# Attention phase: softmax denominators moved off the per-chunk matmuls, with the layer-norm, RMS and projection steps re-spaced and buffer depths rebalanced

A Trainium2 kernel in Tile, reviewed for correctness before it was run.

## The reference

~~~python
import numpy as np
import jax
import jax.numpy as jnp
def _softmax(x, axis=-1):
    return jax.nn.softmax(x, axis=axis)
def _gelu(x):
    return jax.nn.gelu(x, approximate=True)
def _silu(x):
    return jax.nn.silu(x)
def _sigmoid(x):
    return jax.nn.sigmoid(x)
def _layernorm(x, axis=-1, eps=1e-05):
    m = jnp.mean(x, axis=axis, keepdims=True)
    v = jnp.var(x, axis=axis, keepdims=True)
    return (x - m) / jnp.sqrt(v + eps)
def _scatter_add(tgt, idx, src, axis=0):
    return tgt.at[idx].add(src)
def _segment_sum(src, seg, n):
    return jax.ops.segment_sum(src, seg, n)
kernel_name = 'mk_seq_preln_d1_jaxref_r2_746ca2'
def setup_inputs(seed: int=0):
    np.random.seed(seed)
    _w = jnp.asarray
    def _L0_attn_setup():
        import jax, jax.numpy as jnp
        import numpy as np
        B, S, E, H = (2, 1024, 512, 16)
        HD = E // H
        LAMBDA_INIT = 0.8
        EPS = 1e-06
        key = jax.random.key(seed)
        ks = jax.random.split(key, 8)
        return {'x': jax.random.normal(ks[0], (B, S, E), dtype=jnp.float32), 'w_qkv': jax.random.normal(ks[1], (E, 3 * E), dtype=jnp.float32) * E ** (-0.5), 'wo': jax.random.normal(ks[2], (E, E), dtype=jnp.float32) * E ** (-0.5), 'lambda_q1': jax.random.normal(ks[3], (HD,), dtype=jnp.float32) * 0.1, 'lambda_q2': jax.random.normal(ks[4], (HD,), dtype=jnp.float32) * 0.1, 'lambda_k1': jax.random.normal(ks[5], (HD,), dtype=jnp.float32) * 0.1, 'lambda_k2': jax.random.normal(ks[6], (HD,), dtype=jnp.float32) * 0.1, 'norm_w': jnp.ones((H, HD), dtype=jnp.float32)}
    _L0_attn_in = _L0_attn_setup()
    def _L0_ffn_setup():
        import jax, jax.numpy as jnp
        import numpy as np
        def _bitlinear(x, w_latent):
            scale = jax.lax.stop_gradient(jnp.clip(jnp.mean(jnp.abs(w_latent), axis=1, keepdims=True), 1e-05, None))
            tern = jnp.clip(jnp.round(w_latent / scale), -1.0, 1.0)
            w = w_latent + jax.lax.stop_gradient(tern - w_latent)
            return x @ (w * scale).T
        key = jax.random.key(seed)
        ks = jax.random.split(key, 6)
        dim, hidden, rank = (512, 2048, 16)
        B, S = (4, 2048)
        x = jax.random.normal(ks[0], (B, S, dim), dtype=jnp.float32)
        w_fc = 0.02 * jax.random.normal(ks[1], (hidden, dim), dtype=jnp.float32)
        w_proj = 0.02 * jax.random.normal(ks[2], (dim, hidden), dtype=jnp.float32)
        u = 0.02 * jax.random.normal(ks[3], (hidden, rank), dtype=jnp.float32)
        v = 0.02 * jax.random.normal(ks[4], (rank, dim), dtype=jnp.float32)
        fast_b = jax.random.normal(ks[5], (rank, rank), dtype=jnp.float32)
        gate = jnp.float32(0.05)
        return {'x': x, 'fast_b': fast_b, 'w_fc': w_fc, 'w_proj': w_proj, 'u': u, 'v': v, 'gate': gate}
    _L0_ffn_in = _L0_ffn_setup()
    _d = {'L0_attn_x': _L0_attn_in['x'], 'L0_attn_w_qkv': _L0_attn_in['w_qkv'], 'L0_attn_wo': _L0_attn_in['wo'], 'L0_attn_lambda_q1': _L0_attn_in['lambda_q1'], 'L0_attn_lambda_q2': _L0_attn_in['lambda_q2'], 'L0_attn_lambda_k1': _L0_attn_in['lambda_k1'], 'L0_attn_lambda_k2': _L0_attn_in['lambda_k2'], 'L0_attn_norm_w': _L0_attn_in['norm_w'], 'L0_ffn_fast_b': _L0_ffn_in['fast_b'], 'L0_ffn_w_fc': _L0_ffn_in['w_fc'], 'L0_ffn_w_proj': _L0_ffn_in['w_proj'], 'L0_ffn_u': _L0_ffn_in['u'], 'L0_ffn_v': _L0_ffn_in['v'], 'L0_ffn_gate': _L0_ffn_in['gate']}
    _x0 = _d['L0_attn_x']
    _d['L0_attn_x'] = jax.random.normal(jax.random.fold_in(jax.random.key(seed), 1), (8, 1024, 512), dtype=_x0.dtype)
    del _x0
    return _d
def reference(L0_attn_x, L0_attn_w_qkv, L0_attn_wo, L0_attn_lambda_q1, L0_attn_lambda_q2, L0_attn_lambda_k1, L0_attn_lambda_k2, L0_attn_norm_w, L0_ffn_fast_b, L0_ffn_w_fc, L0_ffn_w_proj, L0_ffn_u, L0_ffn_v, L0_ffn_gate):
    def _L0_attn_ref(x, w_qkv, wo, lambda_q1, lambda_q2, lambda_k1, lambda_k2, norm_w):
        import jax, jax.numpy as jnp
        import numpy as np
        B, S, E, H = (2, 1024, 512, 16)
        HD = E // H
        LAMBDA_INIT = 0.8
        EPS = 1e-06
        b, s, e = x.shape
        qkv = x @ w_qkv
        q, k, v = jnp.split(qkv, 3, axis=-1)
        def to_heads(t):
            return t.reshape(b, s, H, HD).transpose(0, 2, 1, 3)
        q, k, v = (to_heads(q), to_heads(k), to_heads(v))
        q1, q2 = jnp.split(q, 2, axis=-1)
        k1, k2 = jnp.split(k, 2, axis=-1)
        scale = 1.0 / jnp.sqrt(jnp.asarray(HD, dtype=x.dtype))
        a1 = jax.nn.softmax(jnp.einsum('bhsd,bhtd->bhst', q1, k1) * scale, axis=-1)
        a2 = jax.nn.softmax(jnp.einsum('bhsd,bhtd->bhst', q2, k2) * scale, axis=-1)
        lam = jnp.exp(jnp.dot(lambda_q1, lambda_k1)) - jnp.exp(jnp.dot(lambda_q2, lambda_k2)) + LAMBDA_INIT
        a = a1 - lam * a2
        out = jnp.einsum('bhst,bhtd->bhsd', a, v)
        rms = jnp.sqrt(jnp.mean(out * out, axis=-1, keepdims=True) + EPS)
        out_n = out / rms * norm_w[None, :, None, :] * (1.0 - LAMBDA_INIT)
        out_cat = out_n.reshape(b, H * s, HD)
        out_final = out_cat.transpose(0, 2, 1).reshape(b, s, e)
        return out_final @ wo
    def _L0_ffn_ref(x, fast_b, w_fc, w_proj, u, v, gate):
        import jax, jax.numpy as jnp
        import numpy as np
        def _bitlinear(x, w_latent):
            scale = jax.lax.stop_gradient(jnp.clip(jnp.mean(jnp.abs(w_latent), axis=1, keepdims=True), 1e-05, None))
            tern = jnp.clip(jnp.round(w_latent / scale), -1.0, 1.0)
            w = w_latent + jax.lax.stop_gradient(tern - w_latent)
            return x @ (w * scale).T
        h = _bitlinear(x, w_fc) + gate * (x @ v.T @ fast_b.T @ u.T)
        r = jnp.maximum(h, 0.0)
        return _bitlinear(r * r, w_proj)
    x = L0_attn_x
    x = x + _L0_attn_ref(_layernorm(x, axis=-1), L0_attn_w_qkv, L0_attn_wo, L0_attn_lambda_q1, L0_attn_lambda_q2, L0_attn_lambda_k1, L0_attn_lambda_k2, L0_attn_norm_w)
    x = x + _L0_ffn_ref(_layernorm(x, axis=-1), L0_ffn_fast_b, L0_ffn_w_fc, L0_ffn_w_proj, L0_ffn_u, L0_ffn_v, L0_ffn_gate)
    return x
_drawn_inputs = setup_inputs
def setup_inputs(seed=0):
    import zlib
    import numpy as np
    out = dict(_drawn_inputs(seed))
    spreads = {'L0_attn_norm_w': (1.0, 0.2)}
    factors = {'L0_attn_lambda_q1': 2.892,
     'L0_attn_lambda_k1': 5.667,
     'L0_attn_lambda_k2': 3.179,
     'L0_ffn_fast_b': 8.0,
     'L0_ffn_u': 8.0,
     'L0_ffn_v': 8.0}
    for name, (base, spread) in spreads.items():
        noise = np.random.default_rng([zlib.crc32(name.encode()), seed]).standard_normal(out[name].shape)
        drawn = base * np.exp(spread * noise) if base else spread * noise
        out[name] = jnp.asarray(drawn.astype(out[name].dtype))
    for name, factor in factors.items():
        out[name] = (out[name] * factor).astype(out[name].dtype)
    return out
~~~

## The kernel before

This version passed the check below.

~~~python
from contextlib import ExitStack
import concourse.bass as bass
import concourse.tile as tile
from concourse import mybir
from concourse.masks import make_identity
from concourse._compat import with_exitstack
F32 = mybir.dt.float32
F32R = mybir.dt.float32r
AF = mybir.ActivationFunctionType
ALU = mybir.AluOpType
AX = mybir.AxisListType
ET = mybir.EngineType
PSUM = bass.MemoryType.PSUM
DRAM = bass.MemoryType.DRAM
P = 128
LN_EPS = 1e-5
RMS_EPS = 1e-6
LAMBDA_INIT = 0.8
@with_exitstack
def attention_phase(ctx, tc, consts, x, w_qkv, wo, lq1, lq2, lk1, lk2, norm_w, x1_dram, dpool):
    nc = tc.nc
    B, S, E = x.shape
    H, HD = norm_w.shape
    KC = E // P
    NS = S // P
    NHP = H // 2
    HS = S // 2
    SCALE = float(HD) ** -0.5
    ident, neg_half = consts
    wpool = ctx.enter_context(tc.tile_pool(name="a_w", bufs=1))
    wqk = wpool.tile([P, KC, 2 * E], F32, name="wqk")
    wv = wpool.tile([P, KC, E], F32, name="wv")
    wo_sb = wpool.tile([P, KC, E], F32, name="wo_sb")
    nw = wpool.tile([P, NHP, 2, 2, HD], F32, name="nw")
    nlam = wpool.tile([P, 1], F32, name="nlam")
    ones = wpool.tile([P, HD], F32, name="ones")
    nc.gpsimd.memset(ones, 1.0)
    one2 = wpool.tile([P, P], F32R, name="one2")
    nms = [wpool.tile([P, HS], F32R, name=f"nms{i}") for i in range(3)]
    for t in (one2, *nms):
        nc.gpsimd.memset(t.bitcast(F32), 0.0)
    for sm in range(2):
        nc.gpsimd.memset(one2[64 * sm : 64 * sm + 2, :].bitcast(F32), 1.0)
    wsrc = w_qkv.rearrange("(kc p) n -> p kc n", p=P)
    nc.sync.dma_start(wqk, wsrc[:, :, : 2 * E])
    with tc.tile_pool(name="a_stage", bufs=1) as stage:
        lam_in = stage.tile([P, 4, HD], F32, name="lam_in")
        for i, src in enumerate((lq1, lq2, lk1, lk2)):
            nc.sync.dma_start(lam_in[:, i, :], src.partition_broadcast(P))
        lam_pr = stage.tile([P, 2, HD], F32, name="lam_pr")
        nc.vector.tensor_mul(lam_pr, lam_in[:, 0:2, :], lam_in[:, 2:4, :])
        lam_s = stage.tile([P, 2], F32, name="lam_s")
        nc.vector.tensor_reduce(lam_s, lam_pr, AX.X, ALU.add)
        lam_e = stage.tile([P, 2], F32, name="lam_e")
        nc.scalar.activation(lam_e, lam_s, AF.Exp)
        nc.vector.tensor_sub(nlam, lam_e[:, 1:2], lam_e[:, 0:1])
        nc.vector.tensor_scalar_add(nlam, nlam, -LAMBDA_INIT)
        nw_in = stage.tile([P, NHP, 2, HD], F32, name="nw_in")
        nc.sync.dma_start(
            nw_in.rearrange("p a h d -> p (a h d)"),
            norm_w.rearrange("h d -> (h d)").partition_broadcast(P),
        )
        for sh in range(2):
            nc.vector.tensor_scalar_mul(nw[:, :, :, sh, :], nw_in, 1.0 - LAMBDA_INIT)
    nc.sync.dma_start(wv, wsrc[:, :, 2 * E :])
    nc.sync.dma_start(wo_sb, wo.rearrange("(kc p) n -> p kc n", p=P))
    p_x = ctx.enter_context(tc.tile_pool(name="a_x", bufs=2))
    p_hT = ctx.enter_context(tc.tile_pool(name="a_hT", bufs=1))
    p_v = ctx.enter_context(tc.tile_pool(name="a_v", bufs=2))
    p_pc = ctx.enter_context(tc.tile_pool(name="a_pc", bufs=3))
    p_tk = ctx.enter_context(tc.tile_pool(name="a_tk", bufs=4))
    p_tq = ctx.enter_context(tc.tile_pool(name="a_tq", bufs=5))
    p_e = ctx.enter_context(tc.tile_pool(name="a_e", bufs=6))
    p_o = ctx.enter_context(tc.tile_pool(name="a_o", bufs=2))
    p_s = ctx.enter_context(tc.tile_pool(name="a_s", bufs=4))
    p_y = ctx.enter_context(tc.tile_pool(name="a_y", bufs=1))
    ps_mx = ctx.enter_context(tc.tile_pool(name="a_ps_mx", bufs=3, space=PSUM))
    ps_1 = ctx.enter_context(tc.tile_pool(name="a_ps_1", bufs=4, space=PSUM))
    ps_acc = ctx.enter_context(tc.tile_pool(name="a_ps_acc", bufs=1, space=PSUM))
    hT_of, v_of, qk_of, og_of = {}, {}, {}, {}
    def one_bank():
        return ps_1.tile([P, 512], F32, tag="one", name="one")
    def begin_batch(b):
        hT_of[b] = p_hT.tile([P, KC, S], F32, tag="hT", name="hT")
        v_of[b] = p_v.tile([P, NS, E], F32, tag="v", name="v")
        qk_of[b] = dpool.tile([2, E, 4, S], F32, tag="qk", name="qk", bufs=2)
    def norm_tile(b, t):
        xs = p_x.tile([P, E], F32, tag="x", name="xs")
        nc.sync.dma_start(xs, x[b, t * P : (t + 1) * P])
        bs = p_s.tile([P, 6], F32, tag="bs", name="bs")
        mv = p_s.tile([P, 2], F32, tag="mv", name="mv")
        nc.vector.bn_stats(bs, xs)
        nc.vector.bn_aggr(mv, bs)
        rs = p_s.tile([P, 1], F32, tag="rs", name="rs")
        nc.gpsimd.tensor_scalar(rs, mv[:, 1:2], LN_EPS, 1.0, ALU.add, ALU.mult)
        nc.gpsimd.tensor_tensor(rs, rs, neg_half[:, 0:1], ALU.pow)
        nc.vector.tensor_scalar(xs, xs, mv[:, 0:1], rs, ALU.subtract, ALU.mult)
        return xs
    def turn_tile(b, t, xs):
        tr = one_bank()
        for kc in range(KC):
            nc.tensor.transpose(tr[:, kc * P : (kc + 1) * P], xs[:, kc * P : (kc + 1) * P], ident)
        return lambda: nc.scalar.copy(
            hT_of[b][:, :, t * P : (t + 1) * P], tr.rearrange("p (k t) -> p k t", k=KC)
        )
    def value_tile(b, c):
        pv = one_bank()
        for kc in range(KC):
            nc.tensor.matmul(
                pv, hT_of[b][:, kc, c * P : (c + 1) * P], wv[:, kc, :],
                start=(kc == 0), stop=(kc == KC - 1),
            )
        return lambda: nc.scalar.copy(v_of[b][:, c, :], pv)
    def project(b, which, blk, half):
        ps = one_bank()
        c0 = which * E + blk * P
        tok = slice(half * HS, half * HS + HS)
        for kc in range(KC):
            nc.tensor.matmul(
                ps, wqk[:, kc, c0 : c0 + P], hT_of[b][:, kc, tok],
                start=(kc == 0), stop=(kc == KC - 1),
            )
        def post():
            by = SCALE if which == 0 else 1.0
            pc = p_pc.tile([P, 2, HS], F32R, tag="pc", name="pc")
            nc.scalar.activation(pc[:, 0, :], ps, AF.Copy, scale=by)
            nc.vector.scalar_tensor_tensor(
                pc[:, 1, :], ps, by, pc[:, 0, :].bitcast(F32), ALU.mult, ALU.subtract
            )
            dst = qk_of[b][which, blk * P : (blk + 1) * P, :, tok]
            for i in range(2):
                four = dst[:, i::2, :] if which == 0 else dst[:, 2 * i : 2 * i + 2, :]
                nc.sync.dma_start(four, pc.bitcast(F32))
        return post
    tk_of, tq_of = {}, {}
    def stack(b, which, h):
        return qk_of[b][which, h * HD : (h + 1) * HD].rearrange("r i t -> (r i) t")
    def load_keys(g):
        tk_of[g] = p_tk.tile([P, S], F32R, tag="tk", name="tk")
        nc.sync.dma_start(tk_of[g].bitcast(F32), stack(g // H, 1, g % H))
    def load_queries(u):
        b, h = divmod(u // 2, H)
        cols = slice((u % 2) * HS, (u % 2) * HS + HS)
        tq_of[u] = p_tq.tile([P, HS], F32R, tag="tq", name="tq")
        nc.sync.dma_start(tq_of[u].bitcast(F32), stack(b, 0, h)[:, cols])
    nm_of, mt_of = {}, {}
    def max_scores(u, i):
        c, kh = divmod(i, 2)
        if i == 0:
            nm_of[u] = p_s.tile([P, 2, 2, 4], F32, tag="nm", name="nm", bufs=2)
        mx = [ps_mx.tile([P, 512], F32, tag="mx", name="mx") for _ in range(2)]
        for sm in range(2):
            rows = slice(64 * sm, 64 * sm + 64)
            nc.tensor.matmul(
                mx[sm], tq_of[u][rows, c * P : (c + 1) * P],
                tk_of[u // 2][rows, kh * 512 : kh * 512 + 512], start=True, stop=True,
            )
        def post():
            for sm in range(2):
                nc.vector.tensor_reduce(
                    nm_of[u][:, kh, sm, c : c + 1], mx[sm], AX.X, ALU.max, negate=True
                )
            if i == 7:
                nm = nm_of[u]
                nc.vector.tensor_tensor(nm[:, 0], nm[:, 0], nm[:, 1], ALU.min)
        return post
    def max_turn(u):
        nm = nm_of.pop(u)
        tr = one_bank()
        nc.tensor.transpose(tr[0:8, 0:P], nm[:, 0].rearrange("p s c -> p (s c)"), ident)
        def post():
            mt = p_s.tile([8, 2, P], F32R, tag="mt", name="mt", bufs=2)
            nc.vector.tensor_copy(mt[:, 0, :], tr[0:8, 0:P])
            nc.vector.tensor_sub(mt[:, 1, :], tr[0:8, 0:P], mt[:, 0, :].bitcast(F32))
            md = dpool.tile([2, 4, 2, P], F32, tag="md", name="md", bufs=4)
            nc.sync.dma_start(md.rearrange("s c a t -> (s c) a t"), mt.bitcast(F32))
            for sm in range(2):
                nc.sync.dma_start(
                    nms[u % 3][64 * sm : 64 * sm + 2].bitcast(F32)
                    .rearrange("a (c t) -> a c t", c=4),
                    md[sm].rearrange("c a t -> a c t"),
                )
        return post
    e_of, acc_of, avs_of = {}, {}, {}
    def exp_scores(u, kc):
        e = p_e.tile([P, 2, HS], F32, tag="e", name="e")
        st = [one_bank() for _ in range(2)]
        for w, m, cols in (
            (one2, nms[u % 3], slice(0, P)),
            (tk_of[u // 2], tq_of[u], slice(kc * P, (kc + 1) * P)),
        ):
            for sm in range(2):
                rows = slice(64 * sm, 64 * sm + 64)
                nc.tensor.matmul(
                    st[sm], w[rows, cols], m[rows, :], start=(w is one2), stop=(w is not one2)
                )
        for sm in range(2):
            nc.scalar.activation(e[:, sm, :], st[sm], AF.Exp)
        e_of[u, kc] = e
    def values(u, kc):
        b, h = divmod(u // 2, H)
        if kc == 0:
            acc_of[u] = ps_acc.tile([P, HS], F32, tag="acc", name="acc")
        acc, e = acc_of[u], e_of.pop((u, kc))
        v = v_of[b][:, kc, h * HD : (h + 1) * HD]
        for g, (w, sm) in enumerate(((v, 0), (v, 1), (ones, 0), (ones, 1))):
            nc.tensor.matmul(
                acc[32 * g : 32 * g + 32, :], w, e[:, sm, :],
                start=(kc == 0), stop=(kc == NS - 1),
            )
    def evict(u):
        avs = p_s.tile([P, HS], F32, tag="avs", name="avs", bufs=2)
        nc.scalar.copy(avs, acc_of.pop(u))
        avs_of[u] = avs
    def heads_out(u):
        avs = avs_of.pop(u)
        to = one_bank()
        for c in range(4):
            nc.tensor.transpose(to[:, c * P : (c + 1) * P], avs[:, c * P : (c + 1) * P], ident)
        def post():
            parts = to.rearrange("p (c s d) -> p c s d", c=4, s=4)
            rc = p_s.tile([P, 4, 2, 1], F32, tag="rc", name="rc")
            nc.vector.reciprocal(rc, parts[:, :, 2:4, 0:1])
            nc.vector.tensor_scalar_mul(rc[:, :, 1, :], rc[:, :, 1, :], nlam)
            o12 = p_s.tile([P, 4, 2, HD], F32, tag="o12", name="o12", bufs=2)
            nc.vector.tensor_mul(o12, parts[:, :, 0:2, :], rc.to_broadcast([P, 4, 2, HD]))
            n = u // 4
            if u % 8 == 0:
                og_of[n // 2] = p_o.tile([P, 2, 4, P], F32, tag="og", name="og")
            col = (u % 4) * HD
            nc.gpsimd.tensor_add(
                og_of[n // 2][:, n % 2, :, col : col + HD], o12[:, :, 0, :], o12[:, :, 1, :]
            )
        return post
    def rms_norm(m):
        og = og_of[m]
        flat = og.rearrange("p n c r -> p (n c r)")
        sq = p_y.tile([P, 2 * 4 * P], F32, tag="sq", name="sq")
        nc.gpsimd.tensor_mul(sq, flat, flat)
        ss = p_s.tile([P, 32], F32, tag="ss", name="ss")
        nc.vector.tensor_reduce(ss, sq.rearrange("p (g d) -> p g d", d=HD), AX.X, ALU.add)
        nc.gpsimd.tensor_scalar(ss, ss, 1.0 / HD, RMS_EPS, ALU.mult, ALU.add)
        nc.gpsimd.tensor_tensor(ss, ss, neg_half, ALU.pow)
        og_g = flat.rearrange("p (g d) -> p g d", d=HD)
        nc.gpsimd.tensor_mul(
            og_g, og_g, ss.rearrange("p (g o) -> p g o", o=1).to_broadcast([P, 32, HD])
        )
        for i in range(2):
            hp = (2 * m + i) % NHP
            nc.gpsimd.tensor_mul(
                og[:, i], og[:, i],
                nw[:, hp : hp + 1].rearrange("p a h s d -> p a (h s d)").to_broadcast([P, 4, P]),
            )
    def output_rows(n):
        b, hp = divmod(n, NHP)
        xr = p_y.tile([P, E], F32, tag="xr", name="xr")
        rows = x[b].rearrange("(d r) e -> r d e", d=HD)
        for r in range(4):
            nc.sync.dma_start(xr[32 * r : 32 * r + 32, :], rows[4 * hp + r])
        py = one_bank()
        for c in range(KC):
            nc.tensor.matmul(
                py, og_of[n // 2][:, n % 2, c, :], wo_sb[:, c, :],
                start=(c == 0), stop=(c == KC - 1),
            )
        def post():
            y = p_y.tile([P, E], F32, tag="y", name="y")
            nc.vector.tensor_add(y, py, xr)
            nc.sync.dma_start(x1_dram[n], y)
        return post
    def prepare(b):
        tiles = {}
        def norm(t):
            tiles[t] = norm_tile(b, t)
        def turn(t):
            return turn_tile(b, t, tiles.pop(t))
        def turn_and_norm(t):
            post = turn(t)
            if t + 2 < NS:
                norm(t + 2)
            return post
        def start():
            begin_batch(b)
            norm(0)
            norm(1)
        steps = [start]
        steps += [lambda t=t: turn_and_norm(t) for t in range(NS)]
        for blk in range(E // P):
            for which in range(2):
                for half in range(2):
                    steps.append(lambda w=which, k=blk, f=half: project(b, w, k, f))
            steps += [lambda c=c: value_tile(b, c) for c in (2 * blk, 2 * blk + 1)]
        return steps
    AHEAD = 16
    NU = B * H * 2
    def whole(step):
        post = step()
        if post:
            post()
    for step in prepare(0):
        whole(step)
    load_keys(0)
    load_queries(0)
    fill, due = [], []
    done = None
    with tc.manual_schedule(engines={ET.PE, ET.Activation, ET.DVE, ET.Pool}):
        for s in range(-AHEAD, NS * NU + 8, 2):
            u, kc = divmod(s, NS)
            um, im = divmod(s + AHEAD, NS)
            if done is not None:
                evict(done)
                done = None
            if um < NU:
                if im == 0 and um + 1 < NU:
                    if um % 2 == 1:
                        load_keys(um // 2 + 1)
                    load_queries(um + 1)
                max_scores(um, im)()
            if 0 <= u < NU:
                if u % (2 * H) == 0 and kc == 0:
                    fill = prepare(u // (2 * H) + 1) if u + 2 * H < NU else []
                exp_scores(u, kc)
                exp_scores(u, kc + 1)
            reduce = max_scores(um, im + 1) if um < NU else None
            if im == 0 and 0 < um <= NU:
                whole(lambda: max_turn(um - 1))
            if kc == 4 and u >= 1:
                whole(lambda: heads_out(u - 1))
                if u % 8 == 0:
                    m = u // 8 - 1
                    due += [lambda m=m: rms_norm(m), lambda: None]
                    due += [lambda n=2 * m + i: output_rows(n) for i in range(2)]
            if reduce:
                reduce()
            post = None
            if kc == 6 and due:
                post = due.pop(0)()
            elif fill and kc in (2, 6):
                post = fill.pop(0)()
            if 2 <= s < NS * NU + 2:
                uv, kv = divmod(s - 2, NS)
                values(uv, kv)
                values(uv, kv + 1)
                if kv == NS - 2:
                    done = uv
            if post:
                post()
        for step in due:
            whole(step)
@with_exitstack
def ffn_phase(ctx, tc, consts, x1_dram, fast_b, w_fc, w_proj, u, v, gate, out):
    nc = tc.nc
    B, S, E = out.shape
    HID, R = u.shape
    KC = E // P
    NJ = HID // P
    NB = HID // 512
    ident, neg_half = consts
    wpool = ctx.enter_context(tc.tile_pool(name="f_w", bufs=1))
    wfc = wpool.tile([P, KC, HID], F32R, name="wfc")
    wpr = wpool.tile([P, NJ, E], F32R, name="wpr")
    us = wpool.tile([P, HID], F32R, name="us")
    m1h = wpool.tile([P, KC, P], F32R, name="m1h")
    m1l = wpool.tile([P, KC, P], F32R, name="m1l")
    s_fc = wpool.tile([P, NJ], F32, name="s_fc")
    s_pr = wpool.tile([P, E], F32, name="s_pr")
    ts = [wpool.tile([P, 512], F32R, name=f"ts{i}") for i in range(2)]
    for t in (*ts, m1h, m1l):
        nc.gpsimd.memset(t.bitcast(F32), 0.0)
    ps_y = ctx.enter_context(tc.tile_pool(name="f_ps_y", bufs=4, space=PSUM))
    ps_f = ctx.enter_context(tc.tile_pool(name="f_ps_f", bufs=2, space=PSUM))
    ps_t = ctx.enter_context(tc.tile_pool(name="f_ps_t", bufs=2, space=PSUM))
    p_x = ctx.enter_context(tc.tile_pool(name="f_x", bufs=2))
    p_h = ctx.enter_context(tc.tile_pool(name="f_h", bufs=2))
    p_hT = ctx.enter_context(tc.tile_pool(name="f_hT", bufs=2))
    p_r = ctx.enter_context(tc.tile_pool(name="f_r", bufs=3))
    p_s = ctx.enter_context(tc.tile_pool(name="f_s", bufs=2))
    p_o = ctx.enter_context(tc.tile_pool(name="f_o", bufs=3))
    def split(hi, lo, src):
        nc.scalar.copy(hi, src)
        nc.vector.tensor_sub(lo, src, hi.bitcast(F32))
    def ternary(pool, w, width, scale):
        sc = pool.tile([P, 2], F32, tag="sc", name="sc")
        nc.vector.tensor_reduce(scale, w, AX.X, ALU.add, apply_absolute_value=True)
        nc.vector.tensor_scalar(scale, scale, 1.0 / width, 1e-5, ALU.mult, ALU.max)
        nc.vector.tensor_scalar_mul(sc[:, 0:1], scale, 0.5)
        nc.vector.tensor_scalar_mul(sc[:, 1:2], scale, -0.5)
        t = pool.tile([P, width], F32, tag="t", name="t")
        nc.vector.tensor_scalar(t, w, sc[:, 1:2], None, ALU.is_lt)
        nc.vector.scalar_tensor_tensor(t, w, sc[:, 0:1], t, ALU.is_gt, ALU.subtract)
        return t
    with (
        tc.tile_pool(name="f_const", bufs=1) as const,
        tc.tile_pool(name="f_stage", bufs=2) as stage,
    ):
        fb_sb = const.tile([R, R], F32, name="fb_sb")
        nc.sync.dma_start(fb_sb, fast_b)
        v_sb = const.tile([R, E], F32, name="v_sb")
        nc.sync.dma_start(v_sb, v)
        g_sb = const.tile([P, 1], F32, name="g_sb")
        nc.sync.dma_start(g_sb, gate.partition_broadcast(P))
        u_sb = const.tile([P, NJ, R], F32, name="u_sb")
        nc.sync.dma_start(u_sb, u.rearrange("(j p) r -> p j r", p=P))
        for j in range(NJ):
            w = stage.tile([P, E], F32, tag="wf", name="wf")
            nc.sync.dma_start(w, w_fc[j * P : (j + 1) * P, :])
            t = ternary(stage, w, E, s_fc[:, j : j + 1])
            tr = ps_t.tile([P, KC, P], F32, tag="tr", name="tr")
            for kc in range(KC):
                nc.tensor.transpose(tr[:, kc, :], t[:, kc * P : (kc + 1) * P], ident)
            nc.scalar.copy(wfc[:, :, j * P : (j + 1) * P], tr)
        rs_fc = const.tile([P, NJ], F32, name="rs_fc")
        nc.vector.reciprocal(rs_fc, s_fc)
        nc.vector.tensor_scalar_mul(rs_fc, rs_fc, g_sb)
        nc.vector.tensor_mul(
            u_sb, u_sb, rs_fc.rearrange("p (j o) -> p j o", o=1).to_broadcast([P, NJ, R])
        )
        uh = const.tile([P, NJ, R], F32R, name="uh")
        nc.vector.tensor_copy(uh, u_sb)
        ur = const.tile([P, NJ, P], F32, name="ur")
        nc.gpsimd.memset(ur, 0.0)
        for i in range(2):
            nc.vector.tensor_copy(ur[:, :, 32 * i : 32 * i + R], uh.bitcast(F32))
            nc.vector.tensor_sub(ur[:, :, 32 * i + R : 32 * i + 2 * R], u_sb, uh.bitcast(F32))
        for jj in range(NJ // 4):
            tr = ps_t.tile([P, 4, P], F32, tag="tr", name="tr")
            for a in range(4):
                nc.tensor.transpose(tr[:, a, :], ur[:, 4 * jj + a, :], ident)
            nc.scalar.copy(us[:, jj * 512 : (jj + 1) * 512], tr.rearrange("p a h -> p (a h)"))
        fbT = const.tile([R, R], F32, name="fbT")
        pf = ps_t.tile([P, 512], F32, tag="tr", name="pf")
        nc.tensor.matmul(pf[0:R, 0:R], fb_sb, ident[0:R, 0:R], start=True, stop=True)
        nc.vector.tensor_copy(fbT, pf[0:R, 0:R])
        pm = ps_t.tile([P, KC, R], F32, tag="tr", name="pm")
        for kc in range(KC):
            nc.tensor.matmul(
                pm[:, kc, :], v_sb[:, kc * P : (kc + 1) * P], fbT, start=True, stop=True
            )
        m1 = const.tile([P, KC, 4, R], F32, name="m1")
        for i in range(4):
            nc.vector.tensor_copy(m1[:, :, i, :], pm)
        m1f = m1.rearrange("p k a r -> p k (a r)")
        nc.vector.tensor_copy(m1h[:, :, 0 : 4 * R], m1f)
        nc.vector.tensor_sub(m1l[:, :, 0 : 4 * R], m1f, m1h[:, :, 0 : 4 * R].bitcast(F32))
    with tc.tile_pool(name="f_stage2", bufs=2) as stage:
        sc4 = stage.tile([P, KC], F32, name="sc4")
        for i in range(KC):
            w = stage.tile([P, HID], F32, tag="wp", name="wp")
            nc.sync.dma_start(w, w_proj[i * P : (i + 1) * P, :])
            t = ternary(stage, w, HID, sc4[:, i : i + 1])
            for jj in range(NJ // 4):
                tr = ps_t.tile([P, 4, P], F32, tag="tr", name="tr")
                for a in range(4):
                    j = 4 * jj + a
                    nc.tensor.transpose(tr[:, a, :], t[:, j * P : (j + 1) * P], ident)
                nc.scalar.copy(wpr[:, 4 * jj : 4 * jj + 4, i * P : (i + 1) * P], tr)
            scb = stage.tile([P, P], F32, tag="scb", name="scb")
            nc.vector.tensor_copy(scb, sc4[:, i : i + 1].to_broadcast([P, P]))
            pb = ps_t.tile([P, 512], F32, tag="tr", name="pb")
            nc.tensor.matmul(pb[:, 0:P], scb, ident, start=True, stop=True)
            nc.scalar.copy(s_pr[:, i * P : (i + 1) * P], pb[:, 0:P])
    NG = B * S // 512
    x_of, hT_of, ts_of = {}, {}, {}
    def norm(g):
        xs = p_x.tile([P, 4, E], F32, tag="x", name="xs")
        nc.sync.dma_start(xs, x1_dram[4 * g : 4 * g + 4].rearrange("n p e -> p n e"))
        hTh = p_hT.tile([P, KC, 512], F32R, tag="hTh", name="hTh")
        hTl = p_hT.tile([P, KC, 512], F32R, tag="hTl", name="hTl")
        mv = p_s.tile([P, 4, 2], F32, tag="mv", name="mv")
        for i in range(4):
            bs = p_s.tile([P, 6], F32, tag="bs", name="bs")
            nc.vector.bn_stats(bs, xs[:, i, :])
            nc.vector.bn_aggr(mv[:, i, :], bs)
        rs = p_s.tile([P, 4], F32, tag="rs", name="rs")
        nc.gpsimd.tensor_scalar(rs, mv[:, :, 1], LN_EPS, 1.0, ALU.add, ALU.mult)
        nc.gpsimd.tensor_tensor(rs, rs, neg_half[:, 0:4], ALU.pow)
        for i in range(4):
            h = p_h.tile([P, E], F32, tag="h", name="h")
            nc.vector.tensor_scalar(
                h, xs[:, i, :], mv[:, i, 0:1], rs[:, i : i + 1], ALU.subtract, ALU.mult
            )
            tr = ps_t.tile([P, KC, P], F32, tag="tr", name="tr")
            for kc in range(KC):
                nc.tensor.transpose(tr[:, kc, :], h[:, kc * P : (kc + 1) * P], ident)
            cols = slice(i * P, (i + 1) * P)
            split(hTh[:, :, cols], hTl[:, :, cols], tr)
        x_of[g], hT_of[g] = xs, (hTh, hTl)
    def low_rank(g):
        pt = ps_t.tile([P, 512], F32, tag="tr", name="pt")
        n = 0
        for kc in range(KC):
            for m in (m1h, m1l):
                for hT in hT_of[g]:
                    nc.tensor.matmul(
                        pt, m[:, kc, :], hT[:, kc, :], start=(n == 0), stop=(n == 4 * KC - 1)
                    )
                    n += 1
        t = ts[g % 2]
        nc.scalar.copy(t[0:32, :], pt[0:32, :])
        th = p_r.tile([64, 512], F32R, tag="th", name="th")
        nc.scalar.copy(th[32:64, :], pt[32:64, :])
        nc.vector.tensor_sub(t[32:64, :], pt[32:64, :], th[32:64, :].bitcast(F32))
        ts_of[g] = t
    def hidden(g, j):
        pf = ps_f.tile([P, 512], F32, tag="f", name="pf")
        cols = slice(j * P, (j + 1) * P)
        for kc in range(KC):
            for i, hT in enumerate(hT_of[g]):
                nc.tensor.matmul(
                    pf, wfc[:, kc, cols], hT[:, kc, :], start=(kc == 0 and i == 0), stop=False
                )
        nc.tensor.matmul(pf, us[:, cols], ts_of[g], start=False, stop=True)
        r = p_r.tile([P, 512], F32, tag="r", name="r")
        nc.scalar.activation(r, pf, AF.Relu, scale=s_fc[:, j : j + 1])
        r2 = p_r.tile([P, 512], F32, tag="r2", name="r2")
        nc.gpsimd.tensor_mul(r2, r, r)
        r2h = p_r.tile([P, 512], F32R, tag="r2h", name="r2h")
        r2l = p_r.tile([P, 512], F32R, tag="r2l", name="r2l")
        nc.vector.tensor_copy(r2h, r2)
        nc.vector.tensor_sub(r2l, r2, r2h.bitcast(F32))
        return r2h, r2l
    def contract(ys, j, r2s):
        for i in range(4):
            for k, r2 in enumerate(r2s):
                nc.tensor.matmul(
                    ys[i], r2[:, i * P : (i + 1) * P], wpr[:, j, :],
                    start=(j == 0 and k == 0), stop=(j == NJ - 1 and k == 1),
                )
    norm(0)
    low_rank(0)
    for g in range(NG):
        ys = [ps_y.tile([P, E], F32, tag="y", name="y") for _ in range(4)]
        pending = []
        for j in range(NJ):
            pending.append((j, hidden(g, j)))
            if len(pending) > 2:
                contract(ys, *pending.pop(0))
            if j == NJ // 2 and g + 1 < NG:
                norm(g + 1)
        if g + 1 < NG:
            low_rank(g + 1)
        for p in pending:
            contract(ys, *p)
        xs = x_of.pop(g)
        for i in range(4):
            b, hp = divmod(4 * g + i, 8)
            o = p_o.tile([P, E], F32, tag="o", name="o")
            nc.vector.tensor_mul(o, ys[i], s_pr)
            nc.gpsimd.tensor_add(o, o, xs[:, i, :])
            rows = out[b].rearrange("(d r) e -> r d e", d=32)
            for r in range(4):
                nc.gpsimd.dma_start(rows[4 * hp + r], o[32 * r : 32 * r + 32, :])
@with_exitstack
def block_kernel(
    ctx: ExitStack, tc: tile.TileContext, x, w_qkv, wo, lq1, lq2, lk1, lk2, norm_w,
    fast_b, w_fc, w_proj, u, v, gate, out,
):
    nc = tc.nc
    B, S, E = x.shape
    cpool = ctx.enter_context(tc.tile_pool(name="consts", bufs=1))
    dpool = ctx.enter_context(tc.tile_pool(name="scratch", bufs=1, space=DRAM))
    ident = cpool.tile([P, P], F32, name="ident")
    make_identity(nc, ident)
    neg_half = cpool.tile([P, 32], F32, name="neg_half")
    nc.gpsimd.memset(neg_half, -0.5)
    consts = (ident, neg_half)
    x1_dram = dpool.tile([B * S // P, P, E], F32, name="x1_dram")
    attention_phase(tc, consts, x, w_qkv, wo, lq1, lq2, lk1, lk2, norm_w, x1_dram, dpool)
    ffn_phase(tc, consts, x1_dram, fast_b, w_fc, w_proj, u, v, gate, out)
_INS = [
    "L0_attn_x", "L0_attn_w_qkv", "L0_attn_wo", "L0_attn_lambda_q1", "L0_attn_lambda_q2",
    "L0_attn_lambda_k1", "L0_attn_lambda_k2", "L0_attn_norm_w", "L0_ffn_fast_b",
    "L0_ffn_w_fc", "L0_ffn_w_proj", "L0_ffn_u", "L0_ffn_v", "L0_ffn_gate",
]
def kernel(**inputs):
    import numpy as np
    import concourse.bacc as bacc
    from concourse.bass_utils import run_bass_kernel_spmd
    nc = bacc.Bacc("TRN2", target_bir_lowering=False, num_devices=1)
    arrays, args = {}, []
    for name in _INS:
        a = np.ascontiguousarray(inputs[name])
        arrays[f"in_{name}"] = a
        args.append(
            nc.dram_tensor(f"in_{name}", a.shape, mybir.dt.from_np(a.dtype), kind="ExternalInput").ap()
        )
    out = nc.dram_tensor("out_0", arrays["in_L0_attn_x"].shape, F32, kind="ExternalOutput").ap()
    with tile.TileContext(nc) as tc:
        block_kernel(tc, *args, out)
    r = run_bass_kernel_spmd(nc, [arrays], core_ids=[0])
    return r.results[0]["out_0"]
~~~

## The change

The change takes the softmax denominator out of the per-chunk PE work. The exponentials of two key chunks share one tile, Pool adds them into a running tile, DVE folds the two halves, and one group of four ones-matmuls per unit sums over the keys. The value matmuls then fill all four column groups with half-width query blocks, so `acc` shrinks to 256 columns. Layer norm and RMS norm are cut into smaller steps spread over the trips, the projections of the next batch are re-spaced, and pool depths are changed to pay for the larger exponential tiles.

~~~diff
--- before.py
+++ after.py
@@ -63,15 +63,16 @@
         for sh in range(2):
             nc.vector.tensor_scalar_mul(nw[:, :, :, sh, :], nw_in, 1.0 - LAMBDA_INIT)
     nc.sync.dma_start(wv, wsrc[:, :, 2 * E :])
     nc.sync.dma_start(wo_sb, wo.rearrange("(kc p) n -> p kc n", p=P))
-    p_x = ctx.enter_context(tc.tile_pool(name="a_x", bufs=2))
+    p_x = ctx.enter_context(tc.tile_pool(name="a_x", bufs=4))
     p_hT = ctx.enter_context(tc.tile_pool(name="a_hT", bufs=1))
     p_v = ctx.enter_context(tc.tile_pool(name="a_v", bufs=2))
-    p_pc = ctx.enter_context(tc.tile_pool(name="a_pc", bufs=3))
-    p_tk = ctx.enter_context(tc.tile_pool(name="a_tk", bufs=4))
+    p_pc = ctx.enter_context(tc.tile_pool(name="a_pc", bufs=2))
+    p_tk = ctx.enter_context(tc.tile_pool(name="a_tk", bufs=3))
     p_tq = ctx.enter_context(tc.tile_pool(name="a_tq", bufs=5))
-    p_e = ctx.enter_context(tc.tile_pool(name="a_e", bufs=6))
+    p_e = ctx.enter_context(tc.tile_pool(name="a_e", bufs=5))
+    p_es = ctx.enter_context(tc.tile_pool(name="a_es", bufs=2))
     p_o = ctx.enter_context(tc.tile_pool(name="a_o", bufs=2))
     p_s = ctx.enter_context(tc.tile_pool(name="a_s", bufs=4))
     p_y = ctx.enter_context(tc.tile_pool(name="a_y", bufs=1))
     ps_mx = ctx.enter_context(tc.tile_pool(name="a_ps_mx", bufs=3, space=PSUM))
@@ -83,9 +84,9 @@
     def begin_batch(b):
         hT_of[b] = p_hT.tile([P, KC, S], F32, tag="hT", name="hT")
         v_of[b] = p_v.tile([P, NS, E], F32, tag="v", name="v")
         qk_of[b] = dpool.tile([2, E, 4, S], F32, tag="qk", name="qk", bufs=2)
-    def norm_tile(b, t):
+    def norm_stats(b, t):
         xs = p_x.tile([P, E], F32, tag="x", name="xs")
         nc.sync.dma_start(xs, x[b, t * P : (t + 1) * P])
         bs = p_s.tile([P, 6], F32, tag="bs", name="bs")
         mv = p_s.tile([P, 2], F32, tag="mv", name="mv")
@@ -93,8 +94,10 @@
         nc.vector.bn_aggr(mv, bs)
         rs = p_s.tile([P, 1], F32, tag="rs", name="rs")
         nc.gpsimd.tensor_scalar(rs, mv[:, 1:2], LN_EPS, 1.0, ALU.add, ALU.mult)
         nc.gpsimd.tensor_tensor(rs, rs, neg_half[:, 0:1], ALU.pow)
+        return xs, mv, rs
+    def norm_apply(xs, mv, rs):
         nc.vector.tensor_scalar(xs, xs, mv[:, 0:1], rs, ALU.subtract, ALU.mult)
         return xs
     def turn_tile(b, t, xs):
         tr = one_bank()
@@ -180,11 +183,13 @@
                     .rearrange("a (c t) -> a c t", c=4),
                     md[sm].rearrange("c a t -> a c t"),
                 )
         return post
-    e_of, acc_of, avs_of = {}, {}, {}
+    e_of, es_of, acc_of, avs_of = {}, {}, {}, {}
     def exp_scores(u, kc):
-        e = p_e.tile([P, 2, HS], F32, tag="e", name="e")
+        if kc % 2 == 0:
+            e_of[u, kc // 2] = p_e.tile([P, 2, 2, HS], F32, tag="e", name="e")
+        e = e_of[u, kc // 2]
         st = [one_bank() for _ in range(2)]
         for w, m, cols in (
             (one2, nms[u % 3], slice(0, P)),
             (tk_of[u // 2], tq_of[u], slice(kc * P, (kc + 1) * P)),
@@ -194,64 +199,96 @@
                 nc.tensor.matmul(
                     st[sm], w[rows, cols], m[rows, :], start=(w is one2), stop=(w is not one2)
                 )
         for sm in range(2):
-            nc.scalar.activation(e[:, sm, :], st[sm], AF.Exp)
-        e_of[u, kc] = e
+            nc.scalar.activation(e[:, kc % 2, sm, :], st[sm], AF.Exp)
+    def add_up(u, kc):
+        e = e_of[u, kc // 2]
+        if kc == 2:
+            es_of[u] = p_es.tile([P, 2, 2, HS], F32, tag="es", name="es")
+            nc.gpsimd.tensor_add(es_of[u], e_of[u, 0], e)
+        elif kc > 2:
+            nc.gpsimd.tensor_add(es_of[u], es_of[u], e)
+    def quarters(out, w, e, start, stop):
+        for g in range(4):
+            nc.tensor.matmul(
+                out[32 * g : 32 * g + 32, :], w,
+                e[:, g // 2, (g % 2) * (HS // 2) : (g % 2 + 1) * (HS // 2)],
+                start=start, stop=stop,
+            )
     def values(u, kc):
         b, h = divmod(u // 2, H)
         if kc == 0:
-            acc_of[u] = ps_acc.tile([P, HS], F32, tag="acc", name="acc")
-        acc, e = acc_of[u], e_of.pop((u, kc))
-        v = v_of[b][:, kc, h * HD : (h + 1) * HD]
-        for g, (w, sm) in enumerate(((v, 0), (v, 1), (ones, 0), (ones, 1))):
-            nc.tensor.matmul(
-                acc[32 * g : 32 * g + 32, :], w, e[:, sm, :],
-                start=(kc == 0), stop=(kc == NS - 1),
-            )
+            acc_of[u] = ps_acc.tile([P, HS // 2], F32, tag="acc", name="acc")
+        quarters(
+            acc_of[u], v_of[b][:, kc, h * HD : (h + 1) * HD], e_of[u, kc // 2][:, kc % 2],
+            kc == 0, kc == NS - 1,
+        )
     def evict(u):
-        avs = p_s.tile([P, HS], F32, tag="avs", name="avs", bufs=2)
-        nc.scalar.copy(avs, acc_of.pop(u))
-        avs_of[u] = avs
+        avs_of[u] = p_s.tile([P, 2, HS // 2], F32, tag="avs", name="avs", bufs=3)
+        nc.scalar.copy(avs_of[u][:, 0, :], acc_of.pop(u))
+    def fold(u):
+        es = es_of[u]
+        nc.vector.tensor_add(es[:, 0], es[:, 0], es[:, 1])
+    def sums(u):
+        ps = one_bank()
+        quarters(ps[:, 0 : HS // 2], ones, es_of.pop(u)[:, 0], True, True)
+        return lambda: nc.scalar.copy(avs_of[u][:, 1, :], ps[:, 0 : HS // 2])
     def heads_out(u):
         avs = avs_of.pop(u)
         to = one_bank()
-        for c in range(4):
-            nc.tensor.transpose(to[:, c * P : (c + 1) * P], avs[:, c * P : (c + 1) * P], ident)
+        for i in range(2):
+            for c in range(2):
+                nc.tensor.transpose(
+                    to[:, (2 * i + c) * P : (2 * i + c + 1) * P],
+                    avs[:, i, c * P : (c + 1) * P], ident,
+                )
         def post():
-            parts = to.rearrange("p (c s d) -> p c s d", c=4, s=4)
-            rc = p_s.tile([P, 4, 2, 1], F32, tag="rc", name="rc")
-            nc.vector.reciprocal(rc, parts[:, :, 2:4, 0:1])
-            nc.vector.tensor_scalar_mul(rc[:, :, 1, :], rc[:, :, 1, :], nlam)
-            o12 = p_s.tile([P, 4, 2, HD], F32, tag="o12", name="o12", bufs=2)
-            nc.vector.tensor_mul(o12, parts[:, :, 0:2, :], rc.to_broadcast([P, 4, 2, HD]))
+            parts = to.rearrange("p (i c s a d) -> p i s c a d", i=2, c=2, s=2, a=2)
+            rc = p_s.tile([P, 2, 2, 2], F32, tag="rc", name="rc")
+            for sm in range(2):
+                nc.vector.reciprocal(rc[:, sm], parts[:, 1, sm, :, :, 0])
+            nc.vector.tensor_scalar_mul(rc[:, 1], rc[:, 1], nlam)
+            o12 = p_s.tile([P, 2, 2, 2, HD], F32, tag="o12", name="o12", bufs=2)
+            for sm in range(2):
+                nc.vector.tensor_mul(
+                    o12[:, sm], parts[:, 0, sm],
+                    rc[:, sm].rearrange("p c (a o) -> p c a o", o=1)
+                    .to_broadcast([P, 2, 2, HD]),
+                )
             n = u // 4
             if u % 8 == 0:
                 og_of[n // 2] = p_o.tile([P, 2, 4, P], F32, tag="og", name="og")
             col = (u % 4) * HD
+            og = og_of[n // 2][:, n % 2, :, col : col + HD]
             nc.gpsimd.tensor_add(
-                og_of[n // 2][:, n % 2, :, col : col + HD], o12[:, :, 0, :], o12[:, :, 1, :]
+                og.rearrange("p (a c) d -> p c a d", a=2), o12[:, 0], o12[:, 1]
             )
         return post
-    def rms_norm(m):
-        og = og_of[m]
-        flat = og.rearrange("p n c r -> p (n c r)")
-        sq = p_y.tile([P, 2 * 4 * P], F32, tag="sq", name="sq")
-        nc.gpsimd.tensor_mul(sq, flat, flat)
-        ss = p_s.tile([P, 32], F32, tag="ss", name="ss")
-        nc.vector.tensor_reduce(ss, sq.rearrange("p (g d) -> p g d", d=HD), AX.X, ALU.add)
+    sq_of, ss_of = {}, {}
+    def rms_squares(m):
+        sq_of[m] = p_y.tile([P, 2 * 4 * P], F32, tag="sq", name="sq")
+        flat = og_of[m].rearrange("p n c r -> p (n c r)")
+        nc.gpsimd.tensor_mul(sq_of[m], flat, flat)
+    def rms_sums(m):
+        ss_of[m] = p_s.tile([P, 32], F32, tag="ss", name="ss")
+        nc.vector.tensor_reduce(
+            ss_of[m], sq_of.pop(m).rearrange("p (g d) -> p g d", d=HD), AX.X, ALU.add
+        )
+    def rms_apply(m):
+        og, ss = og_of[m], ss_of.pop(m)
         nc.gpsimd.tensor_scalar(ss, ss, 1.0 / HD, RMS_EPS, ALU.mult, ALU.add)
         nc.gpsimd.tensor_tensor(ss, ss, neg_half, ALU.pow)
-        og_g = flat.rearrange("p (g d) -> p g d", d=HD)
+        og_g = og.rearrange("p n c (g d) -> p (n c g) d", d=HD)
         nc.gpsimd.tensor_mul(
             og_g, og_g, ss.rearrange("p (g o) -> p g o", o=1).to_broadcast([P, 32, HD])
         )
-        for i in range(2):
-            hp = (2 * m + i) % NHP
-            nc.gpsimd.tensor_mul(
-                og[:, i], og[:, i],
-                nw[:, hp : hp + 1].rearrange("p a h s d -> p a (h s d)").to_broadcast([P, 4, P]),
-            )
+    def rms_weights(n):
+        og, hp = og_of[n // 2][:, n % 2], n % NHP
+        nc.gpsimd.tensor_mul(
+            og, og,
+            nw[:, hp : hp + 1].rearrange("p a h s d -> p a (h s d)").to_broadcast([P, 4, P]),
+        )
     def output_rows(n):
         b, hp = divmod(n, NHP)
         xr = p_y.tile([P, E], F32, tag="xr", name="xr")
         rows = x[b].rearrange("(d r) e -> r d e", d=HD)
@@ -268,24 +305,20 @@
             nc.vector.tensor_add(y, py, xr)
             nc.sync.dma_start(x1_dram[n], y)
         return post
     def prepare(b):
-        tiles = {}
-        def norm(t):
-            tiles[t] = norm_tile(b, t)
-        def turn(t):
-            return turn_tile(b, t, tiles.pop(t))
-        def turn_and_norm(t):
-            post = turn(t)
-            if t + 2 < NS:
-                norm(t + 2)
-            return post
+        stats, tiles = {}, {}
         def start():
             begin_batch(b)
-            norm(0)
-            norm(1)
-        steps = [start]
-        steps += [lambda t=t: turn_and_norm(t) for t in range(NS)]
+            stats[0] = norm_stats(b, 0)
+        def advance(t):
+            post = turn_tile(b, t, tiles.pop(t)) if t >= 0 else None
+            if t + 1 < NS:
+                tiles[t + 1] = norm_apply(*stats.pop(t + 1))
+            if t + 2 < NS:
+                stats[t + 2] = norm_stats(b, t + 2)
+            return post
+        steps = [start] + [lambda t=t: advance(t) for t in range(-1, NS)]
         for blk in range(E // P):
             for which in range(2):
                 for half in range(2):
                     steps.append(lambda w=which, k=blk, f=half: project(b, w, k, f))
@@ -303,9 +336,9 @@
     load_queries(0)
     fill, due = [], []
     done = None
     with tc.manual_schedule(engines={ET.PE, ET.Activation, ET.DVE, ET.Pool}):
-        for s in range(-AHEAD, NS * NU + 8, 2):
+        for s in range(-AHEAD, NS * (NU + 2) + 2, 2):
             u, kc = divmod(s, NS)
             um, im = divmod(s + AHEAD, NS)
             if done is not None:
                 evict(done)
@@ -315,37 +348,48 @@
                     if um % 2 == 1:
                         load_keys(um // 2 + 1)
                     load_queries(um + 1)
                 max_scores(um, im)()
+            if kc == 2 and 1 <= u <= NU:
+                fold(u - 1)
             if 0 <= u < NU:
                 if u % (2 * H) == 0 and kc == 0:
                     fill = prepare(u // (2 * H) + 1) if u + 2 * H < NU else []
                 exp_scores(u, kc)
                 exp_scores(u, kc + 1)
+                add_up(u, kc)
             reduce = max_scores(um, im + 1) if um < NU else None
-            if im == 0 and 0 < um <= NU:
-                whole(lambda: max_turn(um - 1))
-            if kc == 4 and u >= 1:
-                whole(lambda: heads_out(u - 1))
-                if u % 8 == 0:
-                    m = u // 8 - 1
-                    due += [lambda m=m: rms_norm(m), lambda: None]
-                    due += [lambda n=2 * m + i: output_rows(n) for i in range(2)]
+            post = None
+            if kc == 0:
+                if 0 < um <= NU:
+                    whole(lambda: max_turn(um - 1))
+                if 2 <= u <= NU + 1:
+                    whole(lambda: heads_out(u - 2))
+                    if u % 8 == 1:
+                        m = u // 8 - 1
+                        due += [lambda m=m: rms_squares(m), lambda: None]
+                        due += [lambda m=m: rms_sums(m), lambda m=m: rms_apply(m)]
+                        for n in (2 * m, 2 * m + 1):
+                            due += [lambda n=n: rms_weights(n), lambda: None]
+                            due += [lambda n=n: output_rows(n)]
+            if kc == 4 and 1 <= u <= NU:
+                post = sums(u - 1)
             if reduce:
                 reduce()
-            post = None
-            if kc == 6 and due:
-                post = due.pop(0)()
-            elif fill and kc in (2, 6):
-                post = fill.pop(0)()
+            after = None
+            if kc in (2, 4) and due:
+                after = due.pop(0)()
+            elif fill and (kc == 6 or kc == 2 and len(fill) % 4 == 0):
+                after = fill.pop(0)()
             if 2 <= s < NS * NU + 2:
                 uv, kv = divmod(s - 2, NS)
                 values(uv, kv)
                 values(uv, kv + 1)
                 if kv == NS - 2:
                     done = uv
-            if post:
-                post()
+            for step in (post, after):
+                if step:
+                    step()
         for step in due:
             whole(step)
 @with_exitstack
 def ffn_phase(ctx, tc, consts, x1_dram, fast_b, w_fc, w_proj, u, v, gate, out):
~~~

## The check

The check is the build for the chip, then a run in the instruction-level simulator with its race detector on. The run must end, and the outputs must be finite and agree with the reference within bounds. The ways it can end:

A. it passes
B. a data race: two accesses to the same memory (SBUF, PSUM or DRAM) that nothing orders, a PSUM bank conflict among them
C. a semaphore race: a wait that different increments can meet, or an increment or clear that is not ordered with a wait and can change what the wait sees
D. deadlock or hang: instructions wait on each other for ever, whether the build finds the cycle, the simulator stops, or the run times out
E. NaN or inf turns up in an output or on the way
F. wrong values: finite, but they differ from the reference by more than the check allows
G. a read of memory that was never written or still holds another tile's data, or an access out of bounds
H. the build refuses the kernel: no space, an operand or instruction that the hardware rules do not allow, or a check of the builder such as low-precision accumulation
I. the chip stops the program with an error

## The review, before the run

**SBUF space.** All attention pools from `a_w` to `a_y` stay open together; only `a_stage` is closed early. Bytes per partition after the change:
- consts: 640
- `a_w`: 16384 + 8192 + 8192 + 4096 + 32 + 128 + 512 + 6144 = 43680
- `a_x` 8192, `a_hT` 16384, `a_v` 32768, `a_pc` 8192, `a_tk` 12288, `a_tq` 10240
- `a_e`: `[P, 2, 2, HS]` F32 is 8192, times 5 = 40960
- `a_es`: 2 × 8192 = 16384
- `a_o` 8192
- `a_s`: about 11392, of which `avs` takes 6144
- `a_y`: 4096 + 2048 + 2048 = 8192

The sum is about 217,500 bytes, or 212.4 KiB. The Trainium skill's SBUF page gives 224 KiB active and about 208 KiB (212,992 bytes) usable after the DMA-descriptor scratch. The excess is about 4.5 KB.

The old version came to about 182.5 KiB. The cuts to `a_pc` and `a_tk` return 8 KiB, while `a_e`, `a_es`, `a_x` and `avs` add 38 KiB. The FFN peak, with `f_stage2` open, is about 204 KiB and is unchanged.

**Fill queue.** This is a second doubtful place. `prepare` now yields 1 + 9 + 24 = 34 steps, and `fill = prepare(...)` replaces the list every 32 units without draining it. Pops come once per unit at `kc == 6`, plus at `kc == 2` when `len(fill) % 4 == 0` and `due` is empty.

`due` receives ten steps at `u % 8 == 1` and holds the `kc == 2` slot through `u % 8 == 5`.
- Units 0–31: `due` is empty until unit 9. Extra pops fall at units 2, 5, 8, 15 and 22, and the list is empty after unit 28.
- Units 32–63: the only extra pop is at unit 38, with length 28. At the later free trips (units 39, 40, 46–48, 54–56, 62, 63) the lengths are 26, 25, 19, 18, 17, 11, 10, 9, 3 and 2. That makes 33 pops for 34 steps.

At unit 64 the remaining step, `value_tile(2, 7)`, is thrown away. `values(64, 7)` then reads `v_of[2][:, 7]`, which was never written and whose slot last held batch 0. If the build succeeds, the simulator should refuse that read.

**Checked and found safe**
- `tk` with three slots: `load_keys(g+1)` is issued at unit 2g-1. Its slot belonged to g-2, last read in unit 2g-3.
- `e` with five slots: `(u,0)` takes the slot of `(u-2,3)`, whose `values` and `add_up` come earlier in program order.
- `es` with two slots: Pool finishes at `kc == 6` of u. `fold` (DVE) runs at `kc == 2` of u+1 and `sums` (PE) at `kc == 4`. Tile orders them through the tile, and the slot is free before u+2 writes.
- `avs`: `evict` writes half 0 at `kc == 2`, `sums` writes half 1 at `kc == 4`, and `heads_out` reads at the next unit's `kc == 0`.
- PSUM: 3 + 4 + 1 = 8 banks. At most the `sums` bank and the `after` bank are held across `values`, so the four-deep pool cannot block itself.
- `pc` with two slots and `xs` with four (three live) wait only on earlier work.
- `og` with two slots: the ten `due` steps finish five units after they are queued, well before the slot's next first write.
- Tail: the range ends at s = 2064. `sums(255)` is at 2052, `heads_out(255)` is at 2056, and leftover `due` steps run after the loop.
- Layout: the accumulator's partition is (s, a, d) and the query is a·256 + c·128 + p. `"p (i c s a d) -> p i s c a d"` and `"p (a c) d -> p c a d"` agree with that.
- Accumulation: each column group starts its own quadrant, and `sums` uses start and stop on every matmul.
- Numerics: the denominator is still an fp32 sum of the same exponentials, with the same max subtraction.

The place deserving least trust is the pool budget, because the build meets it before any instruction runs. The fill throttle comes next.

Chances: A 2%, B 1%, C 0.5%, D 2%, E 1%, F 2%, G 25%, H 66%, I 0.5%.

Forecast: H

## The result

The version was refused by the build.

~~~text
ValueError: Not enough space for pool "a_y" with 8 kb per partition, max_allocated=0 in MemoryType.SB. There was 3.4375 kb per partition left
  Pool allocated at kernel.py:77
  line 633, in kernel: block_kernel(tc, *args, out)
~~~

## The repair

A later version passed the same check. Against the failing version:

~~~diff
--- before.py
+++ after.py
@@ -64,7 +64,7 @@
             nc.vector.tensor_scalar_mul(nw[:, :, :, sh, :], nw_in, 1.0 - LAMBDA_INIT)
     nc.sync.dma_start(wv, wsrc[:, :, 2 * E :])
     nc.sync.dma_start(wo_sb, wo.rearrange("(kc p) n -> p kc n", p=P))
-    p_x = ctx.enter_context(tc.tile_pool(name="a_x", bufs=4))
+    p_x = ctx.enter_context(tc.tile_pool(name="a_x", bufs=3))
     p_hT = ctx.enter_context(tc.tile_pool(name="a_hT", bufs=1))
     p_v = ctx.enter_context(tc.tile_pool(name="a_v", bufs=2))
     p_pc = ctx.enter_context(tc.tile_pool(name="a_pc", bufs=2))
@@ -72,7 +72,7 @@
     p_tq = ctx.enter_context(tc.tile_pool(name="a_tq", bufs=5))
     p_e = ctx.enter_context(tc.tile_pool(name="a_e", bufs=5))
     p_es = ctx.enter_context(tc.tile_pool(name="a_es", bufs=2))
-    p_o = ctx.enter_context(tc.tile_pool(name="a_o", bufs=2))
+    p_o = ctx.enter_context(tc.tile_pool(name="a_o", bufs=3))
     p_s = ctx.enter_context(tc.tile_pool(name="a_s", bufs=4))
     p_y = ctx.enter_context(tc.tile_pool(name="a_y", bufs=1))
     ps_mx = ctx.enter_context(tc.tile_pool(name="a_ps_mx", bufs=3, space=PSUM))
@@ -256,34 +256,32 @@
                     .to_broadcast([P, 2, 2, HD]),
                 )
             n = u // 4
-            if u % 8 == 0:
-                og_of[n // 2] = p_o.tile([P, 2, 4, P], F32, tag="og", name="og")
+            if u % 4 == 0:
+                og_of[n] = p_o.tile([P, 4, P], F32, tag="og", name="og")
             col = (u % 4) * HD
-            og = og_of[n // 2][:, n % 2, :, col : col + HD]
+            og = og_of[n][:, :, col : col + HD]
             nc.gpsimd.tensor_add(
                 og.rearrange("p (a c) d -> p c a d", a=2), o12[:, 0], o12[:, 1]
             )
         return post
     sq_of, ss_of = {}, {}
-    def rms_squares(m):
-        sq_of[m] = p_y.tile([P, 2 * 4 * P], F32, tag="sq", name="sq")
-        flat = og_of[m].rearrange("p n c r -> p (n c r)")
-        nc.gpsimd.tensor_mul(sq_of[m], flat, flat)
-    def rms_sums(m):
-        ss_of[m] = p_s.tile([P, 32], F32, tag="ss", name="ss")
+    def rms_squares(n):
+        sq_of[n] = p_y.tile([P, 4, P], F32, tag="sq", name="sq")
+        nc.gpsimd.tensor_mul(sq_of[n], og_of[n], og_of[n])
+    def rms_sums(n):
+        ss_of[n] = p_s.tile([P, 16], F32, tag="ss", name="ss")
         nc.vector.tensor_reduce(
-            ss_of[m], sq_of.pop(m).rearrange("p (g d) -> p g d", d=HD), AX.X, ALU.add
-        )
-    def rms_apply(m):
-        og, ss = og_of[m], ss_of.pop(m)
+            ss_of[n], sq_of.pop(n).rearrange("p c (g d) -> p (c g) d", d=HD), AX.X, ALU.add
+        )
+    def rms_apply(n):
+        og, ss = og_of[n], ss_of.pop(n)
         nc.gpsimd.tensor_scalar(ss, ss, 1.0 / HD, RMS_EPS, ALU.mult, ALU.add)
-        nc.gpsimd.tensor_tensor(ss, ss, neg_half, ALU.pow)
-        og_g = og.rearrange("p n c (g d) -> p (n c g) d", d=HD)
+        nc.gpsimd.tensor_tensor(ss, ss, neg_half[:, 0:16], ALU.pow)
+        og_g = og.rearrange("p c (g d) -> p (c g) d", d=HD)
         nc.gpsimd.tensor_mul(
-            og_g, og_g, ss.rearrange("p (g o) -> p g o", o=1).to_broadcast([P, 32, HD])
-        )
-    def rms_weights(n):
-        og, hp = og_of[n // 2][:, n % 2], n % NHP
+            og_g, og_g, ss.rearrange("p (g o) -> p g o", o=1).to_broadcast([P, 16, HD])
+        )
+        hp = n % NHP
         nc.gpsimd.tensor_mul(
             og, og,
             nw[:, hp : hp + 1].rearrange("p a h s d -> p a (h s d)").to_broadcast([P, 4, P]),
@@ -297,7 +295,7 @@
         py = one_bank()
         for c in range(KC):
             nc.tensor.matmul(
-                py, og_of[n // 2][:, n % 2, c, :], wo_sb[:, c, :],
+                py, og_of[n][:, c, :], wo_sb[:, c, :],
                 start=(c == 0), stop=(c == KC - 1),
             )
         def post():
@@ -364,21 +362,19 @@
                     whole(lambda: max_turn(um - 1))
                 if 2 <= u <= NU + 1:
                     whole(lambda: heads_out(u - 2))
-                    if u % 8 == 1:
-                        m = u // 8 - 1
-                        due += [lambda m=m: rms_squares(m), lambda: None]
-                        due += [lambda m=m: rms_sums(m), lambda m=m: rms_apply(m)]
-                        for n in (2 * m, 2 * m + 1):
-                            due += [lambda n=n: rms_weights(n), lambda: None]
-                            due += [lambda n=n: output_rows(n)]
+                    if u % 4 == 1:
+                        n = u // 4 - 1
+                        rms_squares(n)
+                        due += [lambda n=n: rms_sums(n), lambda n=n: rms_apply(n)]
+                        due += [lambda n=n: output_rows(n)]
             if kc == 4 and 1 <= u <= NU:
                 post = sums(u - 1)
             if reduce:
                 reduce()
             after = None
-            if kc in (2, 4) and due:
+            if kc == 4 and due:
                 after = due.pop(0)()
-            elif fill and (kc == 6 or kc == 2 and len(fill) % 4 == 0):
+            elif fill and (kc == 6 or kc == 2 and u % 4 == 2):
                 after = fill.pop(0)()
             if 2 <= s < NS * NU + 2:
                 uv, kv = divmod(s - 2, NS)
~~~

## Which parts matter

Each of these was run through the same check:

- the repair without its part at lines 75 to 75 (from `p_o = ctx.enter_context(tc.tile_pool(name="a_o", bufs=2))`) of the failing version: passed the check
- only the part of the repair at lines 75 to 75 (from `p_o = ctx.enter_context(tc.tile_pool(name="a_o", bufs=2))`) of the failing version: was refused by the build ("ValueError: Not enough space for pool "a_s" with 11.125 kb per partition, max_allocated=0 in MemoryType.SB. There was 10.5625 kb per partition left /   Pool allocated at kernel.py:76 /   line 633, in kernel: block_kernel(tc, *args, out)")
- only the part of the repair at lines 259 to 262 (from `if u % 8 == 0:`) of the failing version: was refused by the build ("ValueError: Input dims and shape must have the same length. input_dims = [["p"], ["n"], ["c"], ["r"]], input_shape = [128, 4, 128] /   line 612, in block_kernel: attention_phase(tc, consts, x, w_qkv, wo, lq1, lq2, lk1, lk2, norm_w, x1_dram, dpool) /   line 380, in attention_phase: after = due.pop(0)()")
- only the part of the repair at lines 300 to 300 (from `py, og_of[n // 2][:, n % 2, c, :], wo_sb[:, c, :],`) of the failing version: was refused by the build ("AssertionError: matmul output partition dimension mismatch: expected 512 (lhsT free dimension), but got 128 /   line 612, in block_kernel: attention_phase(tc, consts, x, w_qkv, wo, lq1, lq2, lk1, lk2, norm_w, x1_dram, dpool) /   line 380, in attention_phase: after = due.pop(0)()")
- the repair without its part at lines 259 to 262 (from `if u % 8 == 0:`) of the failing version: was refused by the build ("AssertionError: tensor_tensor free size mismatch: AP[0] has 512 elements per partition, AP[1] has 1024 elements per partition /   line 629, in kernel: block_kernel(tc, *args, out) /   line 608, in block_kernel: attention_phase(tc, consts, x, w_qkv, wo, lq1, lq2, lk1, lk2, norm_w, x1_dram, dpool)")
- the repair without its part at lines 268 to 286 (from `def rms_squares(m):`) of the failing version: was refused by the build ("ValueError: Input dims and shape must have the same length. input_dims = [["p"], ["n"], ["c"], ["r"]], input_shape = [128, 4, 128] /   line 631, in kernel: block_kernel(tc, *args, out) /   line 610, in block_kernel: attention_phase(tc, consts, x, w_qkv, wo, lq1, lq2, lk1, lk2, norm_w, x1_dram, dpool)")

## Why

**The fault.** The attention pools `a_w` to `a_y` stay open together through `ctx.enter_context`, and the change made them larger than the free SBUF. Sizes per partition:
- `p_e` went from six `[P, 2, HS]` tiles to five `[P, 2, 2, HS]` tiles: 24,576 to 40,960 bytes.
- `p_es` is new: two 8,192-byte tiles, 16,384 bytes.
- `a_x` went from `bufs=2` to `bufs=4`: 4,096 bytes more.
- `avs` went from two to three 2,048-byte slots: 2,048 bytes more.
- `a_pc` and `a_tk` each gave back one 4,096-byte slot.

The net growth is 30,720 bytes, or 30 KiB.

**The message.** `a_y` is the last SBUF pool of the attention phase: `sq` 4,096, `xr` 2,048 and `y` 2,048 bytes make its 8 kb, unchanged by the diff. With 3.4375 kb left, the shortfall is 4.5625 kb. `a_y`, placed last, is named because it is the one that found no room. The `a_o`-only run fits this: it finds 10.5625 kb before `a_s`. Giving back the extra 4 KiB slot makes 14.5625, and less 11.125 for `a_s` that is 3.4375.

The sizes are checked after the phase has been traced. The four partial repairs with shape or size errors stop earlier, during that tracing (the two single-part ones at `due.pop(0)()`), although by the arithmetic the budget is still over in them.

**What the repair saves.**
- `a_x` from four to three slots: 2 KiB.
- `og` from two 4 KiB tiles to three 2 KiB tiles: 2 KiB.
- `sq` from 4 KiB to 2 KiB: 2 KiB.
- `ss` from `[P, 32]` to `[P, 16]` in four slots: 0.25 KiB.

That is 6.25 KiB against a shortfall of 4.5625. This is a cure: the tiles are smaller because RMS norm now works on one head pair at a time.

**What the runs decide.** `bufs=3` for `a_o` has no part in the cure. The repair without it passed, and alone it makes the pool larger and is refused at `a_s`. The rewrites of the `og` allocation and of the `rms_*` functions must go together, since leaving either out gives a shape or size error. The `og_of[n][:, c, :]` line alone gives a matmul dimension mismatch. Those lines follow the new `og` shape.

No run isolates `a_x`. By the arithmetic, dropping it with `a_o` at three slots saves only 4.25 KiB, which is too little. With `a_o` at two slots it saves 6.25 KiB, which would fit. Both are not run.

**A second fault behind the first.** `len(fill) % 4 == 0` together with `due` holding `kc == 2` gives 33 pops for 34 steps in units 32–63. Here `due` fills at units 33, 41, 49 and 57 and is busy for five units each time. The last `value_tile` of the next batch is then replaced unrun.

The repair's `kc == 2 and u % 4 == 2`, with `due` moved to `kc == 4`, gives 32 + 8 = 40 chances. This plays no part in the build message. What the simulator would have said of the old schedule is not run.

**Not settled.** The itemised sum is 217,504 bytes against 212,992, which is 160 bytes less of an excess than the tool's 4,672. Nothing shown says where those 160 bytes go.

## On a chip

No program comes out of the build, so nothing reaches a chip. The limit is a real one: the Trainium skill's SBUF page gives 224 KiB of active SRAM per partition on trn2, of which 16 KiB is reserved for DMA-descriptor scratch, and these pools need about 4.6 KiB more than the rest.

## The review in hindsight

The review was right on letter and cause. The deciding step was summing every pool open at once, small tiles included, and comparing it with the usable space: "The excess is about 4.5 KB." The tool shows 4.5625 kb short, and the review's 11,392 bytes for `a_s` is exactly the tool's 11.125 kb. The comparison with the old total of about 182.5 KiB also showed which lines spent the space.

The sum is 160 bytes below the tool's figure. That did not matter against an excess of 4.5 KB, but it would have mattered in a closer case.

The `fill` count (33 pops for 34 steps) holds when recounted trip by trip, and the repair changes exactly that condition. The build stopped before the simulator could show it, so the predicted refused read is not run.

## What to carry to other kernels

When a change makes a tile wider or adds a pool, multiply bytes by `bufs` for every pool open at the same time, and compare the sum with the usable 208 KiB per partition, not with the 224 KiB active. The pool named in the refusal is the one that found no room; here it was the last one and had not changed, so look for the growth in the diff. A layout change made to save space must reach every user of the tile: four of the partial repairs here were refused with shape or size errors.
